# A change to a kernel

A Trainium2 kernel in Tile. Each change is traced through the code before it is run; then its result is given, and at the end why.

## The inputs

The reference program's inputs, by name, type and shape:

~~~text
L0_attn_x: float32 [8, 1024, 256]
L0_attn_W_kv_down: float32 [256, 128]
L0_attn_W_k_up: float32 [128, 256]
L0_attn_W_v_up: float32 [128, 256]
L0_attn_W_q: float32 [256, 256]
L0_attn_W_q_rope: float32 [256, 32]
L0_attn_W_k_rope: float32 [128, 32]
L0_attn_W_o: float32 [256, 256]
L0_ffn_wqkv: float32 [2, 256, 1536]
L0_ffn_q_scale: float32 [2, 64]
L0_ffn_k_scale: float32 [2, 64]
L0_ffn_wo: float32 [2, 512, 256]
L0_ffn_ln_g: float32 [2, 256]
L0_ffn_ln_b: float32 [2, 256]
L0_ffn_w1: float32 [2, 256, 1364]
L0_ffn_b1: float32 [2, 1364]
L0_ffn_w2: float32 [2, 682, 256]
L0_ffn_b2: float32 [2, 256]
~~~

## The kernel

This version passes the check below. Parts that the changes do not touch are left out, as marked.

~~~python
import itertools
import math
from contextlib import ExitStack
import numpy as np
import concourse.bass as bass
import concourse.tile as tile
from concourse import mybir
from concourse._compat import with_exitstack
from concourse.masks import make_identity
F32 = mybir.dt.float32
AF = mybir.ActivationFunctionType
ALU = mybir.AluOpType
AX = mybir.AxisListType
PSUM = bass.MemoryType.PSUM
P = 128
D = 256
T = 1024
NT = T // P
EPS = 1e-5
MASKED = 1e30
TOP = 3e38
NH, HD, DR = 16, 16, 32
NPAIR = NH // 2
KD = HD + DR
VW = HD + 1
SCALE = 1.0 / math.sqrt(HD + DR)
QS = -SCALE
LOW, HIGH = 1e-30, 1e10
TURN = 1e17
DEPTH, HEADS, DH, WINDOW = 2, 8, 64, 128
INNER = HEADS * DH
HID = int(D * 4 * 2 / 3)
HCH = [(i, min(P, HID - i)) for i in range(0, HID, P)]
NHC = len(HCH)
CH = 512
NCH = T // CH
class Evacuate:
    def __init__(self, nc, pattern):
        self.nc, self.pattern, self.n = nc, pattern, 0
    def __call__(self, out, in_):
        to = self.pattern[self.n % len(self.pattern)]
        self.n += 1
        if to == "v":
            self.nc.vector.tensor_copy(out, in_)
        else:
            self.nc.scalar.copy(out, in_)
# ... lines 47 to 74 left out
):
    nc = tc.nc
    B = x.shape[0]
    const = ctx.enter_context(tc.tile_pool(name="const", bufs=1))
    dram = ctx.enter_context(tc.tile_pool(name="dram", bufs=1, space=bass.MemoryType.DRAM))
    ident = const.tile([P, P], F32, name="ident")
    make_identity(nc, ident)
    half = const.tile([P, 16], F32, name="half")
    nc.gpsimd.memset(half, -0.5)
    x2d = [dram.tile([P, NT, D], F32, tag=f"x2d{b}", name=f"x2d{b}") for b in range(B)]
    def rsqrt(out_, in_, n):
        nc.gpsimd.tensor_tensor(out_, in_, half[:, :n], ALU.pow)
    def norm_transposed(xt, dst, off, wide, tag, small, psum, evac, b):
        norm_some(xt, NT, dst, off, wide, tag, small, psum, evac, b)
    def norm_some(xt, n, dst, off, wide, tag, small, psum, evac, b):
        mv = small.tile([P, n, 2], F32, tag="mv", name=f"mv{b}")
        for t in range(n):
            st = small.tile([P, 6], F32, tag="bnst", name=f"bnst{b}_{t}")
            nc.vector.bn_stats(st, xt[:, t, :])
            nc.vector.bn_aggr(mv[:, t, :], st)
        ve = small.tile([P, n], F32, tag="ve", name=f"ve{b}")
        nc.vector.tensor_scalar(ve, mv[:, :, 1], EPS, None, ALU.add)
        rstd = small.tile([P, n], F32, tag="rstd", name=f"rstd{b}")
        rsqrt(rstd, ve, n)
        for g in range(n // 4):
            xn = wide.tile([P, 4, D], F32, tag=tag, name=f"xn{b}_{g}")
# ... lines 101 to 105 left out
            for c in range(2):
                ps = psum.tile([P, 512], F32, tag="mm", name=f"psn{b}_{g}_{c}")
# ... lines 108 to 110 left out
    def mla(ctx: ExitStack, verdict):
        wp = ctx.enter_context(tc.tile_pool(name="w_mla", bufs=1))
        p1 = ctx.enter_context(tc.tile_pool(name="p1", bufs=1))
        even = ctx.enter_context(tc.tile_pool(name="even", bufs=1))
        xp = ctx.enter_context(tc.tile_pool(name="x_mla", bufs=3))
        odd = ctx.enter_context(tc.tile_pool(name="odd", bufs=1))
        late = ctx.enter_context(tc.tile_pool(name="late", bufs=1))
        small = ctx.enter_context(tc.tile_pool(name="small1", bufs=2))
        pscore = ctx.enter_context(tc.tile_pool(name="pscore", bufs=2, space=PSUM))
        pacc = ctx.enter_context(tc.tile_pool(name="pacc", bufs=1, space=PSUM))
        psum = ctx.enter_context(tc.tile_pool(name="psum1", bufs=2, space=PSUM))
        of = (even, odd)
        on_v, on_a = Evacuate(nc, "v"), Evacuate(nc, "a")
        HALF = [slice(n * 512, (n + 1) * 512) for n in range(2)]
        def load_x(b):
            xt = xp.tile([P, NT, D], F32, tag="x", name=f"x{b}")
            for g in range(2):
                nc.sync.dma_start(
                    xt[:, 4 * g : 4 * g + 4, :],
                    x[b, g * 512 : (g + 1) * 512].rearrange("(t p) d -> p t d", p=P),
                )
            return xt
        def times(out, w, rhs, start, stop):
            nc.tensor.matmul(out, w, rhs, start=start, stop=stop)
        def flip(out, t):
            nc.tensor.transpose(out, t, ident)
        first = load_x(0)
        wkvd = wp.tile([P, 2, P], F32, name="wkvd")
        nc.scalar.dma_start(wkvd, W_kv_down.rearrange("(c p) d -> p c d", p=P))
        wqrope = wp.tile([P, 2, DR], F32, name="wqrope")
        wkrope = wp.tile([P, DR], F32, name="wkrope")
        nc.scalar.dma_start(wqrope, W_q_rope.rearrange("(c p) d -> p c d", p=P))
        nc.scalar.dma_start(wkrope, W_k_rope)
        tab = wp.tile([P, 2, T], F32, name="tab")
        nc.scalar.dma_start(tab, rope_tab)
        wqnat = wp.tile([P, 2, D], F32, name="wqnat")
        nc.sync.dma_start(wqnat, W_q.rearrange("(c p) d -> p c d", p=P))
        wknat = wp.tile([P, D], F32, name="wknat")
        nc.sync.dma_start(wknat, W_k_up)
        wv = wp.tile([P, D], F32, name="wv")
        nc.sync.dma_start(wv, W_v_up)
        wout = late.tile([P, 2, D], F32, name="wout")
        nc.sync.dma_start(wout, W_o.rearrange("(c p) d -> p c d", p=P))
        wqr = wp.tile([P, 2, P], F32, name="wqr")
        wkr = wp.tile([P, 1, P], F32, name="wkr")
        HR = DR // 2
# ... lines 157 to 161 left out
        wq = wp.tile([P, 2, 2, 4, 2, HD], F32, name="wq")
        wk = wp.tile([P, 2, 4, 2, HD], F32, name="wk")
        mask = wp.tile([P, 2], F32, name="mask")
# ... lines 165 to 178 left out
        for i in range(2):
            t = of[i].tile([P, NT, NH * VW + 32 - VW], F32, name=f"v{i}")
# ... lines 181 to 183 left out
        ers = [late.tile([P, 1280 + 2048 * c], F32, name=f"er{c}") for c in range(2)]
        most = wp.tile([P, B * 12], F32, name="most")
        least = wp.tile([P, B * 12], F32, name="least")
        class Batch:
            def __init__(self, b):
                self.b = b
                self.sums = {}
            def load(self):
                self.x = load_x(self.b) if self.b else first
            def statistics(self, n, part):
                b = self.b
                if part == 0:
                    if n == 0:
                        self.found = []
                    self.mv = small.tile([P, 4, 2], F32, tag="mv", name=f"mv{b}_{n}")
                mv = self.mv
                st = small.tile([P, 2, 6], F32, tag="bnst", name=f"bnst{b}_{n}_{part}")
# ... lines 201 to 206 left out
                ve = small.tile([P, 4], F32, tag="ve", name=f"ve{b}_{n}")
                nc.vector.tensor_scalar(ve, mv[:, :, 1], EPS, None, ALU.add)
                rstd = small.tile([P, 4], F32, tag="rstd", name=f"rstd{b}_{n}")
                rsqrt(rstd, ve, 4)
                self.found.append((mv, rstd))
            def normalise(self, n, part):
                mv, rstd = self.found[n]
                if part == 0:
                    if n == 0:
                        self.xn = []
                    self.xn.append(p1.tile([P, 4, D], F32, tag="xn", name=f"xn{self.b}_{n}", bufs=3))
                xn = self.xn[n]
                for i in (2 * part, 2 * part + 1):
                    nc.vector.tensor_scalar(
                        xn[:, i, :], self.x[:, 4 * n + i, :], mv[:, i, 0:1], rstd[:, i : i + 1],
                        ALU.subtract, ALU.mult,
                    )
            def turn(self, n):
                if n == 0:
                    self.xnT = p1.tile([P, 2, T], F32, tag="xnT", name=f"xnT{self.b}")
                for c in range(2):
                    ps = psum.tile([P, 512], F32, tag="mm", name=f"psn{self.b}_{n}_{c}")
                    for i in range(4):
                        flip(ps[:, i * P : (i + 1) * P], self.xn[n][:, i, c * P : (c + 1) * P])
                    on_a(self.xnT[:, c, HALF[n]], ps)
            def dense(self, name, ws, rhs, n, c):
                if c == 0:
                    self.sums[name, n] = psum.tile([P, 512], F32, tag="mm", name=f"{name}{self.b}_{n}")
                ps = self.sums[name, n]
                times(ps, ws[c], rhs[c][:, HALF[n]], c == 0, c == len(ws) - 1)
                return self.sums.pop((name, n)) if c == len(ws) - 1 else None
            def down(self, n, c):
                if n == c == 0:
                    self.xnc = [self.xnT[:, 0, :], self.xnT[:, 1, :]]
                    self.ckvT = p1.tile([P, T], F32, tag="ckvT", name=f"ckvT{self.b}")
                ps = self.dense("psc", [wkvd[:, 0, :], wkvd[:, 1, :]], self.xnc, n, c)
                if ps is not None:
                    on_a(self.ckvT[:, HALF[n]], ps)
            def rope_q(self, n, c):
                if n == c == 0:
                    self.rq = p1.tile([P, T], F32, tag="rq", name=f"rq{self.b}")
                ps = self.dense("psrq", [wqr[:, 0, :], wqr[:, 1, :]], self.xnc, n, c)
                if ps is not None:
                    nc.vector.tensor_tensor(self.rq[:, HALF[n]], ps, tab[:, 0, HALF[n]], ALU.mult)
            def rope_k(self, n):
                if n == 0:
                    self.rk = p1.tile([P, T], F32, tag="rk", name=f"rk{self.b}")
                ps = self.dense("psrk", [wkr[:, 0, :]], [self.ckvT], n, 0)
                nc.vector.tensor_tensor(self.rk[:, HALF[n]], ps, tab[:, 1, HALF[n]], ALU.mult)
            def query(self, m, n, c):
                if m == 0 and n == 1 and c == 0:
                    self.q = of[self.b % 2].tile([P, 2, T], F32, tag="q", name=f"q{self.b}")
                ps = self.dense(f"psq{m}_", [wq[:, 0, m, :], wq[:, 1, m, :]], self.xnc, n, c)
                if ps is not None:
                    on_a(self.q[:, m, HALF[n]], ps)
            def keys(self, m, n):
                if n == 0:
                    if m == 0:
                        self.k = []
                    for e in range(2):
                        g = 2 * m + e
                        self.k.append(of[self.b % 2].tile([P, T], F32, tag=f"k{g}", name=f"k{self.b}_{g}"))
                ps = self.dense(f"psk{m}_", [wk[:, m, :]], [self.ckvT], n, 0)
                for e in range(2):
                    nc.scalar.activation(
                        self.k[2 * m + e][:, HALF[n]], ps, AF.Identity, scale=mask[:, e : e + 1]
                    )
            def value(self, g):
                self.v = vs[self.b % 2]
                ps = psum.tile([P, 512], F32, tag="mm", name=f"psv{self.b}_{g}")
                for i in range(2):
                    t = 2 * g + i
                    times(ps[:, i * D : (i + 1) * D], self.ckvT[:, t * P : (t + 1) * P], wv, True, True)
                on_v(
                    self.v[:, 2 * g : 2 * g + 2, : NH * VW].rearrange("p a (h d) -> p a h d", h=NH)[..., :HD],
                    ps.rearrange("p (a h d) -> p a h d", a=2, h=NH),
                )
            def block(self, c, kb):
                q0 = max(c * 512, kb * P)
                w = (c + 1) * 512 - q0
                at = 0
                for i in list(range(4 * c + 1)) + [4 * c + 1, 4 * c + 3, 4 * c + 2]:
                    if i == kb:
                        break
                    at += (c + 1) * 512 - max(c * 512, i * P)
                return q0, w, ers[c][:, at : at + w]
            def rotary(self, c, kb):
                q0, w, er = self.block(c, kb)
                ps = psum.tile([P, 512], F32, tag="mm", name=f"psR{self.b}_{c}_{kb}")
                times(ps[:, :w], self.rk[:, kb * P : (kb + 1) * P], self.rq[:, q0 : q0 + w], True, True)
                n = 12 * self.b + 8 * (1 - c) + kb
                nc.scalar.activation(er, ps[:, :w], AF.Exp, scale=SCALE, accum_out=most[:, n : n + 1])
                nc.vector.tensor_reduce(least[:, n : n + 1], er, AX.X, ALU.min)
                if q0 == kb * P:
                    nc.gpsimd.affine_select(
                        out=er[:, :P], in_=er[:, :P], pattern=[[1, P]],
                        compare_op=ALU.is_ge, fill=0.0, base=0, channel_multiplier=-1,
                    )
            def start(self):
                b = self.b
                self.onat = late.tile([P, NT, NH, HD], F32, tag="onat", name=f"onat{b}")
                self.rs = small.tile([P, NT, NH], F32, tag="rs", name=f"rs{b}")
                self.acc = {}
            def scores(self, key, parts):
                two = [pscore.tile([P, 2, 512], F32, tag="sc", name=f"sc{self.b}_{key}_{i}") for i in range(2)]
# ... lines 312 to 322 left out
                for i, sc in enumerate(two):
                    pt = late.tile([P, 2, 512], F32, tag="pt", name=f"pt{self.b}_{key}_{i}", bufs=6)
                    nc.scalar.activation(pt, sc, AF.Exp, scale=SCALE)
                    pts.append(pt)
                return pts
            def turned(self, parts, pts):
                c, g, kb = parts[0]
                _, w, er = self.block(c, kb)
                if len(parts) == 2 and parts[1][1] == g:
                    er = ers[c][:, sum(512 for i in range(4 * c + 1)) :][:, :512]
                    w = 512
                er = er.unsqueeze(1)
                for pt in pts:
                    t = pt.rearrange("p j (s w) -> p (j s) w", w=w)
                    nc.vector.tensor_tensor(t, t, er.to_broadcast([P, 1024 // w, w]), ALU.mult)
            def values(self, parts, pts):
                lo, ended = 0, []
                for c, g, kb in parts:
                    q0, w, _ = self.block(c, kb)
                    if kb == 0:
                        self.acc[g] = pacc.tile([P, 512], F32, tag=f"acc{g % 2}", name=f"acc{self.b}_{c}_{g}")
# ... lines 344 to 351 left out
                    if kb == 4 * c + 3:
                        oT = late.tile([P, 512], F32, tag="oaT", name=f"oaT{self.b}_{c}_{g}", bufs=2)
# ... lines 354 to 356 left out
            def finished(self, c, g, oT):
                ps = psum.tile([P, 4, 4, 32], F32, tag="mm", name=f"pst{self.b}_{c}_{g}")
                for i in range(4):
                    flip(ps[:, i].rearrange("p h d -> p (h d)"), oT[:, i * P : (i + 1) * P])
                r = self.rs[:, 4 * c : 4 * c + 4, 4 * g : 4 * g + 4]
                nc.vector.reciprocal(r, ps[:, :, :, HD])
                nc.vector.tensor_tensor(
                    self.onat[:, 4 * c : 4 * c + 4, 4 * g : 4 * g + 4, :], ps[:, :, :, :HD],
                    r.unsqueeze(3).to_broadcast([P, 4, 4, HD]), ALU.mult,
                )
            def out_turn(self, t):
                if t == 4:
                    self.oTs, self.adds = {}, {}
                elif t == 0:
                    verdict(self.rs.rearrange("p t h -> p (t h)"), f"a{self.b}")
                ps = psum.tile([P, 4, P], F32, tag="mm", name=f"pso{self.b}_{t}")
                for i in range(4):
                    flat = self.onat[:, t + i // 2].rearrange("p h d -> p (h d)")
                    flip(ps[:, i, :], flat[:, (i % 2) * P : (i % 2 + 1) * P])
                self.oTs[t] = late.tile([P, 4, P], F32, tag="oT", name=f"oT{self.b}_{t}", bufs=2)
                on_a(self.oTs[t], ps)
            def out_add(self, t, i):
                if i == 0:
                    self.adds[t] = psum.tile([P, 2, D], F32, tag="mm", name=f"psx{self.b}_{t}")
                ps = self.adds[t]
                for c in range(2):
                    times(ps[:, i], self.oTs[t][:, 2 * i + c, :], wout[:, c, :], c == 0, c == 1)
                if i == 1:
                    del self.oTs[t], self.adds[t]
                    two = slice(t, t + 2)
                    nc.vector.tensor_tensor(self.x[:, two, :], ps, self.x[:, two, :], ALU.add)
                    nc.sync.dma_start(x2d[self.b][:, two], self.x[:, two, :])
        beside = {}
        def at(step, who, name, *args):
            beside.setdefault(step, []).append((who, name, args))
# ... lines 392 to 431 left out
        def do(b, step, only=(-1, 0, 1)):
            for who, name, args in beside.get(step, []):
                if who in only and 0 <= b + who < B:
                    getattr(batches[b + who], name)(*args)
# ... lines 436 to 444 left out
        E = mybir.EngineType
# ... lines 446 to 465 left out
        ok = small.tile([P, 2, B * 12], F32, tag="okr", name="okr", bufs=1)
        nc.vector.tensor_scalar(ok[:, 0, :], most, TURN, None, ALU.is_le)
        nc.vector.tensor_scalar(ok[:, 1, :], least, 1 / TURN, None, ALU.is_ge)
        verdict.add(ok.rearrange("p m n -> p (m n)"), "turn")
    ST = CH // P
    NF = HID // P
    FULL = NF * P
    REST = HID - FULL
    def local(ctx: ExitStack, verdict):
        wa = ctx.enter_context(tc.tile_pool(name="w_att", bufs=1))
        small = ctx.enter_context(tc.tile_pool(name="small3", bufs=4))
        px = ctx.enter_context(tc.tile_pool(name="l_x", bufs=3))
        pxT = ctx.enter_context(tc.tile_pool(name="l_xT", bufs=2))
        p1 = ctx.enter_context(tc.tile_pool(name="l1", bufs=1))
        p2 = ctx.enter_context(tc.tile_pool(name="l2", bufs=2))
        ppair = [ctx.enter_context(tc.tile_pool(name="pair0", bufs=1, space=PSUM))]
        psum = ctx.enter_context(tc.tile_pool(name="psum3", bufs=2, space=PSUM))
        ppair.append(ctx.enter_context(tc.tile_pool(name="pair1", bufs=1, space=PSUM)))
        pacc = ctx.enter_context(tc.tile_pool(name="pacc3", bufs=1, space=PSUM))
        evac = Evacuate(nc, "a")
        ones = p1.tile([P, 32], F32, name="ones_l")
        nc.gpsimd.memset(ones, 1.0)
        rest_hid = p1.tile([P, CH], F32, name="rest_hid")
        nc.gpsimd.memset(rest_hid, 0.0)
        nc.gpsimd.memset(rest_hid[32:64], 1.0)
        stats = p1.tile([P, 2, B * DEPTH * NT], F32, name="stats")
        xs = [dram.tile([P, NT, D], F32, tag=f"xs{b}", name=f"xs{b}") for b in range(B)]
        ys = [dram.tile([T + 1, D], F32, tag=f"y{i}", name=f"y{i}") for i in range(3)]
        zero = p1.tile([1, P], F32, name="zero")
        nc.gpsimd.memset(zero, 0.0)
        for y in ys:
            nc.sync.dma_start(y[0:1, P:], zero)
        H = DH // 2
        def load_attention(l):
            w = {}
            w["qkv"] = wa.tile([P, 2, 3 * INNER], F32, tag="qkv", name=f"l_qkv{l}")
            nc.sync.dma_start(w["qkv"], wqkv[l].rearrange("(c p) e -> p c e", p=P))
            for name, src in (("cos", xpos_cos), ("sin", xpos_sin)):
                w[name] = wa.tile([P, NT, 2, DH], F32, tag=name, name=f"l_{name}{l}")
                nc.scalar.dma_start(w[name], src)
                f = wa.tile([P, 2, DH], F32, tag=f"f{name}", name=f"l_f{name}{l}")
                for i, sc_ in enumerate((q_scale, k_scale)):
                    if name == "cos":
                        nc.scalar.dma_start(f[:, i, :], sc_[l].partition_broadcast(P))
                    else:
                        nc.scalar.dma_start(f[:, i, :H], sc_[l, H:].partition_broadcast(P))
                        nc.scalar.dma_start(f[:, i, H:], sc_[l, :H].partition_broadcast(P))
                nc.vector.tensor_tensor(
                    w[name], w[name], f.unsqueeze(1).to_broadcast([P, NT, 2, DH]), ALU.mult
                )
            return w
        def load_o(l):
            w = wa.tile([P, 4, D], F32, tag="o", name=f"l_o{l}")
            for g in range(2):
                for j in range(4):
                    h = 4 * g + j
                    nc.sync.dma_start(
                        w[32 * j : 32 * j + 32, 2 * g : 2 * g + 2],
                        wo[l, h * DH : (h + 1) * DH].rearrange("(a p) e -> p a e", a=2),
                    )
            return w
        def load_mlp(l):
            w = {}
            w["1"] = wa.tile([P, 2, 2 * NF + 1, P], F32, tag="1", name=f"l_1{l}")
            w["b1"] = wa.tile([P, 2 * NF + 1], F32, tag="b1", name=f"l_b1{l}")
            w["2"] = wa.tile([P, NF + 1, D], F32, tag="2", name=f"l_2{l}")
            w["gain"] = wa.tile([P, 2], F32, tag="gain", name=f"l_g{l}")
            w["shift"] = wa.tile([P, 2], F32, tag="shift", name=f"l_s{l}")
# ... lines 534 to 563 left out
        def load_x2(b, n):
            xt = p1.tile([P, ST, D], F32, tag="x2", name=f"x2_{b}_{n}")
            nc.sync.dma_start(xt, x2d[b][:, ST * n : ST * n + ST])
            return xt
        def statistics(t, key):
            mv = small.tile([P, ST, 2], F32, tag="mv", name=f"mv{key}")
            for i in range(ST):
                st = small.tile([P, 6], F32, tag="bnst", name=f"bnst{key}_{i}")
                nc.vector.bn_stats(st, t[:, i, :])
                nc.vector.bn_aggr(mv[:, i, :], st)
            ve = small.tile([P, ST], F32, tag="ve", name=f"ve{key}")
            nc.vector.tensor_scalar(ve, mv[:, :, 1], EPS, None, ALU.add)
            rstd = small.tile([P, ST], F32, tag="rstd", name=f"rstd{key}")
            rsqrt(rstd, ve, ST)
            return mv, rstd
        def normalise(t, found):
            mv, rstd = found
            for i in range(ST):
                nc.vector.tensor_scalar(
                    t[:, i, :], t[:, i, :], mv[:, i, 0:1], rstd[:, i : i + 1], ALU.subtract, ALU.mult
                )
        def turn(dst, off, t, key, w=None):
            for c in range(2):
                ps = psum.tile([P, CH], F32, tag="mm", name=f"pst{key}_{c}")
                for i in range(ST):
                    nc.tensor.transpose(ps[:, i * P : (i + 1) * P], t[:, i, c * P : (c + 1) * P], ident)
                if w is None:
                    evac(dst[:, c, off : off + CH], ps)
                else:
                    nc.scalar.activation(
                        dst[:, c, off : off + CH], ps, AF.Identity, scale=w["gain"][:, c : c + 1],
                        bias=w["shift"][:, c : c + 1],
                    )
        def stream(b, l):
            xs_ = px.tile([P, NT, D], F32, tag="xs", name=f"xs{b}_{l}")
# ... lines 599 to 609 left out
            xT = pxT.tile([P, 2, T + 1], F32, tag="xT", name=f"xT{b}_{l}")
# ... lines 611 to 614 left out
        qT = p1.tile([P, 4, T], F32, name="qT")
        pairs = [pool.tile([P, 4, 2 * P], F32, name=f"pair{i}") for i, pool in enumerate(ppair)]
# ... lines 617 to 619 left out
        class Pass:
            def __init__(self, n, l, b, w, x_, xT):
                self.n, self.l, self.b, self.w, self.x_, self.xT = n, l, b, w, x_, xT
                self.y = ys[n % 3]
                self.hs, self.rot, self.vs, self.kTs, self.pts, self.oTs = {}, {}, {}, {}, {}, {}
            def key(self, i):
                return f"{self.b}_{self.l}_{i}"
            def left(self, i):
                return (self.xT[:, 0, 1 + i * P : 1 + (i + 1) * P], self.xT[:, 1, i * P : (i + 1) * P])
            def qk(self, i):
                key, w = self.key(i), self.w
                A, S = w["cos"], w["sin"]
# ... lines 632 to 638 left out
                sq = p1.tile([P, 2, HEADS, DH], F32, tag="sq", name=f"sq{key}")
                nc.scalar.activation(sq, qk, AF.Square)
                t1 = p1.tile([P, 2, HEADS, DH], F32, tag="t1", name=f"t1{key}", bufs=3)
                nc.vector.tensor_tensor(t1, qk, A[:, i].unsqueeze(2).to_broadcast([P, 2, HEADS, DH]), ALU.mult)
                t2 = p1.tile([P, 2, HEADS, DH], F32, tag="t2", name=f"t2{key}")
# ... lines 644 to 648 left out
                ss = small.tile([P, 2, HEADS], F32, tag="ss", name=f"ss{key}")
                nc.vector.tensor_reduce(ss, sq, AX.X, ALU.add)
                nc.vector.tensor_scalar(ss, ss, 1e-24, None, ALU.max)
                rn = small.tile([P, 2, HEADS], F32, tag="rn", name=f"rn{key}")
# ... lines 653 to 656 left out
            def v(self, i):
                key = self.key(i)
                pv = psum.tile([P, INNER], F32, tag="mm", name=f"pv{key}")
                for c in range(2):
                    nc.tensor.matmul(
                        pv, self.left(i)[c], self.w["qkv"][:, c, 2 * INNER :], start=(c == 0), stop=(c == 1)
                    )
                self.vs[i] = p1.tile([P, INNER], F32, tag="v", name=f"v{key}", bufs=6)
                evac(self.vs[i], pv)
            def transposes(self, i, n):
# ... lines 667 to 669 left out
                else:
                    dst = self.kTs[i] = p1.tile([P, 4, P], F32, tag="kT", name=f"kT{key}", bufs=2)
                ps = psum.tile([P, 4, P], F32, tag="mm", name=f"psq{key}_{n}")
# ... lines 673 to 678 left out
            def scores(self, i, g):
# ... lines 680 to 695 left out
                pt = p1.tile([P, 4, 2 * P], F32, tag="pt", name=f"pt{key}", bufs=5)
                nc.scalar.activation(pt[:, :, : n * P], flat[:, :, : n * P], AF.Exp, scale=-1.0)
                nc.gpsimd.affine_select(
                    out=pt[:, :, :P], in_=pt[:, :, :P], pattern=[[0, 4], [1, P]],
# ... lines 700 to 707 left out
            def values(self, i, turn):
                vs, pts = self.vs, self.pts
                if turn == 0:
                    self.o = pacc.tile([P, 2, 4, P], F32, tag="acc", name=f"o{self.key(i)}")
# ... lines 712 to 733 left out
            def divide(self, i):
                key, oTs, o = self.key(i), self.oTs, self.o
                s = o[:, :, 2, :]
                rs = p2.tile([P, 2, P], F32, tag="lrs", name=f"rs{key}")
                nc.vector.reciprocal(rs, s)
                if i % 2 == 0:
                    oTs[i // 2] = p2.tile([P, 4, 2 * P], F32, tag="oT", name=f"oT{key}")
# ... lines 741 to 747 left out
            def output(self, n):
# ... lines 749 to 751 left out
                ps = psum.tile([P, 2, D], F32, tag="mm", name=f"psw{key}_{n}")
# ... lines 753 to 764 left out
                if o == 0:
                    self.hs[m - 1] = p2.tile([P, ST, D], F32, tag="h", name=f"h{key}_{m - 1}")
# ... lines 767 to 772 left out
        def look_at_chunk(k):
            if k < len(chunks):
                n, m = chunks[k]
                found[k] = statistics(made[n].hs[m], f"h{made[n].key(m)}")
        def norm_chunk(k):
            if k < len(chunks):
                n, m = chunks[k]
                normalise(made[n].hs[m], found.pop(k))
        def turn_chunk(k, w):
            if k < len(chunks):
                n, m = chunks[k]
                ds[k] = p2.tile([P, 2, CH], F32, tag="d", name=f"d{made[n].key(m)}")
                turn(ds[k], 0, made[n].hs.pop(m), f"h{made[n].key(m)}", w)
        def mlp():
# ... lines 787 to 793 left out
            for k, (q, n) in enumerate(chunks):
# ... lines 795 to 797 left out
                def up(i):
                    ps = psum.tile([P, CH], F32, tag="mm", name=f"ag{key}_{i}")
                    for c in range(2):
                        nc.tensor.matmul(ps, w["1"][:, c, i, :], d[:, c, :], start=(c == 0), stop=(c == 1))
                    return ps
                hid = p1.tile([P, NF, CH], F32, tag="hid", name=f"hid{key}")
                for i in range(NF):
                    gate = up(2 * i + 1)
                    a = up(2 * i)
                    ge = p2.tile([P, CH], F32, tag="ge", name=f"ge{key}_{i}")
                    nc.scalar.activation(ge, gate, AF.Gelu, bias=w["b1"][:, 2 * i + 1 : 2 * i + 2])
                    nc.vector.scalar_tensor_tensor(
                        hid[:, i, :], a, w["b1"][:, 2 * i : 2 * i + 1], ge, ALU.add, ALU.mult
# ... lines 811 to 813 left out
                ge = p2.tile([P, CH], F32, tag="ge", name=f"ge{key}_{NF}")
                last = slice(2 * NF, 2 * NF + 1)
                nc.scalar.activation(
                    ge[:REST], both[64 : 64 + REST], AF.Gelu, bias=w["b1"][64 : 64 + REST, last]
                )
                nc.vector.scalar_tensor_tensor(
# ... lines 820 to 825 left out
                for g in range(ST // 2):
                    two = slice(ST * n + 2 * g, ST * n + 2 * g + 2)
                    ps = psum.tile([P, 2, D], F32, tag="mm", name=f"psy{key}_{g}")
# ... lines 829 to 850 left out
        LAG = 11
        windows = len(passes) * NT
        streams = {}
        def ahead(n):
            if n < len(passes):
                l, b = passes[n]
                if n not in streams:
                    streams[n] = stream(b, l)
                return next(streams[n])
# ... lines 860 to 866 left out
        def each(step, name, back, *args):
            j = step - back
            if 0 <= j < windows:
                n, i = divmod(j, NT)
                getattr(made[n], name)(i, *args)
        E = mybir.EngineType
        with tc.manual_schedule(engines={E.PE, E.DVE, E.Activation, E.Pool}):
            for step in range(windows + LAG):
                n, i = divmod(step, NT)
                if step < windows and i == 0:
                    l, b = passes[n]
                    if n and b == 0:
                        o = w["o"]
                        w = load_attention(l)
                        w["o"] = o
                    made[n] = Pass(n, l, b, w, *ready.pop(n))
                late = step < windows and n and i == 0 and b == 0
                attend = step < windows and not late
                end = windows + 2 <= step < windows + 4
                each(step, "transposes", 2, 0)
                each(step, "values", 4, 0)
                each(step, "scores", 3, 0)
                each(step, "transposes", 2, 1)
                if attend:
                    each(step, "qk", 0)
                else:
                    for _ in range(1 + end):
                        next(units, None)
                each(step, "scores", 3, 1)
                each(step, "values", 4, 1)
                if attend:
                    each(step, "v", 0)
                    if step >= LAG:
                        next(units, None)
                j = step - 6
                if 0 <= j < windows and j % 2 == 0:
                    made[j // NT].output(j % NT // 2)
                elif 0 <= j < windows - 1 and (j + 1) % (B * NT) == 0:
                    w["o"] = load_o(passes[(j + 1) // NT][0])
                if step >= LAG - 2 and not end:
                    next(units, None)
                if late:
                    each(step, "qk", 0)
                    each(step, "v", 0)
                if i >= NT - 5 and step < windows:
                    got = ahead(n + 1)
                    if got:
                        ready[n + 1] = got
            for _ in units:
                pass
        ok = p1.tile([P, 2, B * DEPTH * NT], F32, name="okl")
        for m, top in enumerate((HIGH, 1 / LOW)):
            nc.vector.tensor_scalar(ok[:, m, :], stats[:, m, :], top, None, ALU.is_le)
        verdict.add(ok.rearrange("p m n -> p (m n)"), "local")
    def general_mla(ctx: ExitStack):
        wp = ctx.enter_context(tc.tile_pool(name="w_mla", bufs=1))
        xp = ctx.enter_context(tc.tile_pool(name="x_mla", bufs=2))
        p1 = ctx.enter_context(tc.tile_pool(name="p1", bufs=1))
        p2 = ctx.enter_context(tc.tile_pool(name="p2", bufs=2))
        small = ctx.enter_context(tc.tile_pool(name="small1", bufs=4))
        psum = ctx.enter_context(tc.tile_pool(name="psum1", bufs=3, space=PSUM))
        evac = Evacuate(nc, "va")
        def load_x(b):
            xt = xp.tile([P, NT, D], F32, tag="x", name=f"x{b}")
            for g in range(2):
                nc.sync.dma_start(
                    xt[:, 4 * g : 4 * g + 4, :],
                    x[b, g * 512 : (g + 1) * 512].rearrange("(t p) d -> p t d", p=P),
                )
            return xt
        xt = load_x(0)
        wkvd = wp.tile([P, 2, P], F32, name="wkvd")
        nc.sync.dma_start(wkvd, W_kv_down.rearrange("(c p) d -> p c d", p=P))
        wqa = wp.tile([P, 2, P], F32, name="wqa")
        wqb = wp.tile([P, 2, P], F32, name="wqb")
        wka = wp.tile([P, P], F32, name="wka")
        wkb = wp.tile([P, P], F32, name="wkb")
        wq = wp.tile([P, 2, NPAIR, P], F32, name="wq")
        wk = wp.tile([P, NPAIR, P], F32, name="wk")
        for t in (wqa, wqb, wka, wkb, wq, wk):
            nc.gpsimd.memset(t, 0.0)
        HR = DR // 2
# ... lines 949 to 970 left out
        cosT = wp.tile([P, T], F32, name="cosT")
        nc.sync.dma_start(cosT, rope_cos)
        sinT = wp.tile([P, T], F32, name="sinT")
        nc.sync.dma_start(sinT, rope_sin)
        wv = wp.tile([P, D], F32, name="wv")
        nc.sync.dma_start(wv, W_v_up)
        wout = wp.tile([P, 2, D], F32, name="wout")
        nc.sync.dma_start(wout, W_o.rearrange("(c p) d -> p c d", p=P))
        mask = wp.tile([P, T], F32, name="mask")
# ... lines 980 to 984 left out
        def rope(dst, wa, wb, rhs, scale, name):
            k = len(rhs)
            for n in range(2):
                cols = slice(n * 512, (n + 1) * 512)
                parts = []
                for w, tab, s in ((wa, cosT, "a"), (wb, sinT, "b")):
                    ps = psum.tile([P, 512], F32, tag="mm", name=f"ps{name}{s}{n}")
                    for c in range(k):
                        nc.tensor.matmul(ps, w[c], rhs[c][:, cols], start=(c == 0), stop=(c == k - 1))
                    r = p2.tile([P, 512], F32, tag=f"rope{s}", name=f"r{name}{s}{n}", bufs=1)
# ... lines 995 to 997 left out
        for b in range(B):
            xnT = p2.tile([P, 2, T], F32, tag="xnT", name=f"xnT{b}")
            norm_transposed(xt, xnT, 0, p2, "xn", small, psum, evac, f"a{b}")
            ckvT = p2.tile([P, T], F32, tag="ckvT", name=f"ckvT{b}")
            for n in range(2):
                cols = slice(n * 512, (n + 1) * 512)
                ps = psum.tile([P, 512], F32, tag="mm", name=f"psc{b}_{n}")
# ... lines 1005 to 1007 left out
            rq = p2.tile([P, T], F32, tag="rq", name=f"rq{b}")
            rope(rq, [wqa[:, 0, :], wqa[:, 1, :]], [wqb[:, 0, :], wqb[:, 1, :]],
                 [xnT[:, 0, :], xnT[:, 1, :]], QS, f"q{b}_")
            rk = p2.tile([P, T], F32, tag="rk", name=f"rk{b}")
            rope(rk, [wka], [wkb], [ckvT], 1.0, f"k{b}_")
            v = p2.tile([P, NT, D], F32, tag="v", name=f"v{b}")
            for g in range(NT // 2):
                ps = psum.tile([P, 512], F32, tag="mm", name=f"psv{b}_{g}")
# ... lines 1016 to 1022 left out
            onat = p1.tile([P, NT, D], F32, tag="onat", name=f"onat{b}")
            for pr in range(NPAIR):
                qp = p2.tile([P, T], F32, tag="qp", name=f"qp{b}_{pr}")
                kp = p2.tile([P, T], F32, tag="kp", name=f"kp{b}_{pr}")
                for n in range(2):
                    cols = slice(n * 512, (n + 1) * 512)
                    ps = psum.tile([P, 512], F32, tag="mm", name=f"psk{b}_{pr}_{n}")
                    nc.tensor.matmul(ps, wk[:, pr, :], ckvT[:, cols], start=True, stop=True)
                    nc.vector.tensor_tensor(kp[:, cols], ps, rk[:, cols], ALU.add)
                    ps = psum.tile([P, 512], F32, tag="mm", name=f"psq{b}_{pr}_{n}")
# ... lines 1033 to 1037 left out
                acc = psum.tile([P, NT, 2, HD], F32, tag="acc", name=f"acc{b}_{pr}", bufs=1)
                sums = small.tile([P, NT, 2], F32, tag="sums", name=f"sums{b}_{pr}")
                for qt in range(NT):
                    nk = (qt + 1) * P
                    scs = []
                    for j in range(2):
                        rows = slice(64 * j, 64 * j + KD)
                        sc = psum.tile([P, T], F32, tag="big", name=f"sc{b}_{pr}_{qt}_{j}", bufs=2)
# ... lines 1046 to 1051 left out
                    for j, sc in enumerate(scs):
                        h = 2 * pr + j
                        key = f"{b}_{h}_{qt}"
                        pt = p2.tile([P, T], F32, tag="p", name=f"p{key}", bufs=3)
                        low = small.tile([P, 1], F32, tag="low", name=f"low{key}")
# ... lines 1057 to 1060 left out
                        nc.scalar.activation(
                            pt[:, :nk], pt[:, :nk], AF.Exp, bias=low, scale=-1.0,
                            accum_out=sums[:, qt, j : j + 1],
                        )
                        for g0 in range(0, qt + 1, 4):
                            g1 = min(qt + 1, g0 + 4)
                            ps = psum.tile([P, 512], F32, tag="mm", name=f"pst{key}_{g0}")
# ... lines 1068 to 1072 left out
                            pT = p2.tile([P, 512], F32, tag="pT", name=f"pT{key}_{g0}", bufs=4)
# ... lines 1074 to 1079 left out
                rs = small.tile([P, NT, 2], F32, tag="rs", name=f"rs{b}_{pr}")
# ... lines 1081 to 1085 left out
            for t in range(NT):
                ps = psum.tile([P, 512], F32, tag="mm", name=f"pso{b}_{t}")
                for c in range(2):
                    nc.tensor.transpose(ps[:, c * P : (c + 1) * P], onat[:, t, c * P : (c + 1) * P], ident)
                oT = p2.tile([P, 2, P], F32, tag="oT", name=f"oT{b}_{t}")
                evac(oT.rearrange("p c t -> p (c t)"), ps[:, :D])
                ps = psum.tile([P, 512], F32, tag="mm", name=f"psx{b}_{t}")
# ... lines 1093 to 1098 left out
    def load_layer(l, wf):
        w = {}
        w["qkv"] = wf.tile([P, 2, 3 * INNER], F32, name=f"wqkv{l}")
        w["o"] = wf.tile([P, INNER // P, D], F32, name=f"wo{l}")
        w["1"] = wf.tile([P, 2, 2 * HID], F32, name=f"w1_{l}")
        w["2"] = wf.tile([P, NHC, D], F32, name=f"w2_{l}")
# ... lines 1105 to 1111 left out
        w["g"] = wf.tile([P, 2], F32, name=f"lng{l}")
        w["b"] = wf.tile([P, 2], F32, name=f"lnb{l}")
        w["b2"] = wf.tile([P, 2], F32, name=f"b2_{l}")
        w["b1"] = wf.tile([P, 2, NHC], F32, name=f"b1_{l}")
# ... lines 1116 to 1128 left out
    def load_tables(wf, tmp):
        raw = {}
        for name, src in (("cos", xpos_cos), ("sin", xpos_sin)):
            raw[name] = tmp.tile([P, NT, 2, DH], F32, name=f"x{name}")
            nc.sync.dma_start(raw[name], src)
        H = DH // 2
        for l in range(DEPTH):
            s = tmp.tile([P, 2, DH], F32, name=f"sc{l}")
            r = tmp.tile([P, 2, DH], F32, name=f"scr{l}")
# ... lines 1138 to 1141 left out
            for name, f in (("cos", s), ("sin", r)):
                W[l][name] = wf.tile([P, NT, 2, DH], F32, name=f"{name}{l}")
# ... lines 1144 to 1146 left out
    def general_local(ctx: ExitStack):
        p1 = ctx.enter_context(tc.tile_pool(name="f1", bufs=1))
        p2 = ctx.enter_context(tc.tile_pool(name="f2", bufs=2))
        p3 = ctx.enter_context(tc.tile_pool(name="f3", bufs=3))
        small = ctx.enter_context(tc.tile_pool(name="small2", bufs=4))
        psum = ctx.enter_context(tc.tile_pool(name="psum2", bufs=3, space=PSUM))
        evac = Evacuate(nc, "va")
        mask = p1.tile([P, 2, WINDOW], F32, name="mask2")
# ... lines 1155 to 1163 left out
        ones = p1.tile([P, P], F32, name="ones")
        nc.gpsimd.memset(ones, 1.0)
        mean = p1.tile([P, P], F32, name="mean")
        nc.gpsimd.memset(mean, 1.0 / D)
        def load_x2(b):
            xt = p2.tile([P, NT, D], F32, tag="x2", name=f"x2_{b}")
            nc.sync.dma_start(xt, x2d[b])
            return xt
        def stream(name):
            t = p3.tile([P, 2, T + 1], F32, tag="xT", name=name)
            nc.gpsimd.memset(t[:, 1, 0:1], 0.0)
            return t
        def window(l, b, w, xT, before):
            key = f"{b}_{l}_{w}"
            A, S = W[l]["cos"], W[l]["sin"]
            lhs = (xT[:, 0, 1 + w * P : 1 + (w + 1) * P], xT[:, 1, w * P : (w + 1) * P])
            qk = psum.tile([P, 2, HEADS, DH], F32, tag="big", name=f"qk{key}", bufs=2)
# ... lines 1181 to 1186 left out
            pv = psum.tile([P, INNER], F32, tag="mm", name=f"pv{key}")
# ... lines 1188 to 1191 left out
            v = p3.tile([P, INNER], F32, tag="v", name=f"v{key}")
            evac(v, pv)
            qn = p2.tile([P, 2, HEADS, DH], F32, tag="qn", name=f"qn{key}")
            nc.scalar.activation(qn, qk, AF.Square)
            ss = small.tile([P, 2, HEADS], F32, tag="ss", name=f"ss{key}")
            nc.vector.tensor_reduce(ss, qn, AX.X, ALU.add)
            nc.vector.tensor_scalar(ss, ss, 1e-24, None, ALU.max)
            rn = small.tile([P, 2, HEADS], F32, tag="rn", name=f"rn{key}")
            rsqrt(rn.rearrange("p i h -> p (i h)"), ss.rearrange("p i h -> p (i h)"), 2 * HEADS)
            nc.vector.tensor_tensor(qn, qk, rn.unsqueeze(3).to_broadcast([P, 2, HEADS, DH]), ALU.mult)
            rot = p2.tile([P, 2, HEADS, DH], F32, tag="rot", name=f"rot{key}")
# ... lines 1203 to 1205 left out
            t2 = p1.tile([P, 2, HEADS, DH], F32, tag="t2", name=f"t2{key}")
            H = DH // 2
# ... lines 1208 to 1214 left out
            for i, pool in ((0, p2), (1, p3)):
                ps = psum.tile([P, 4, P], F32, tag="mm", name=f"psq{key}_{i}")
# ... lines 1217 to 1219 left out
                t = pool.tile([P, 4, P], F32, tag="qT" if i == 0 else "kT", name=f"qkT{key}_{i}")
# ... lines 1221 to 1226 left out
            acc = psum.tile([P, HEADS, DH], F32, tag="acc", name=f"acc{key}", bufs=1)
            sums = small.tile([P, HEADS], F32, tag="wsums", name=f"sums{key}")
            for g in range(2):
                sc = psum.tile([P, 4, 2, WINDOW], F32, tag="big", name=f"sc{key}_{g}", bufs=2)
                pt = p2.tile([P, 4, 2, WINDOW], F32, tag="p", name=f"p{key}_{g}")
                for i in range(4):
# ... lines 1233 to 1238 left out
                    low = small.tile([P, 1], F32, tag="wlow", name=f"low{key}_{h}")
# ... lines 1240 to 1243 left out
                    nc.scalar.activation(
                        pt[:, i, first:], pt[:, i, first:], AF.Exp, bias=low, scale=-1.0,
                        accum_out=sums[:, h : h + 1],
                    )
                per = 4 // len(blocks)
                for i0 in range(0, 4, per):
                    ps = psum.tile([P, 4, P], F32, tag="mm", name=f"pst{key}_{g}_{i0}")
# ... lines 1251 to 1253 left out
                    pT = p3.tile([P, 4, P], F32, tag="pT", name=f"pT{key}_{g}_{i0}")
# ... lines 1255 to 1261 left out
            rs = small.tile([P, HEADS], F32, tag="wrs", name=f"rs{key}")
            nc.vector.reciprocal(rs, sums)
            o = p1.tile([P, HEADS, DH], F32, tag="o", name=f"o{key}")
            nc.vector.tensor_tensor(o, acc, rs.unsqueeze(2).to_broadcast([P, HEADS, DH]), ALU.mult)
            return (kT, v), o.rearrange("p h d -> p (h d)")
        def attention(l, b, xT):
            xA = stream(f"xA{b}_{l}")
            kv = None
            for n in range(NCH):
                oT = p1.tile([P, 4, CH], F32, tag="oT", name=f"oT{b}_{l}_{n}")
                for i in range(CH // P):
                    kv, o = window(l, b, n * (CH // P) + i, xT, kv)
                    ps = psum.tile([P, 4, P], F32, tag="mm", name=f"pso{b}_{l}_{n}_{i}")
# ... lines 1275 to 1278 left out
                for m in range(2):
                    ps = psum.tile([P, CH], F32, tag="mm", name=f"psw{b}_{l}_{n}_{m}")
# ... lines 1281 to 1287 left out
        def mlp(l, b, xA):
            xM = stream(f"xM{b}_{l}")
            w = W[l]
            for n in range(NCH):
                key = f"{b}_{l}_{n}"
                h = (xA[:, 0, 1 + n * CH : 1 + (n + 1) * CH], xA[:, 1, n * CH : (n + 1) * CH])
                mu = psum.tile([P, CH], F32, tag="mm", name=f"mu{key}")
                for c in range(2):
                    nc.tensor.matmul(mu, mean, h[c], start=(c == 0), stop=(c == 1))
                d = p1.tile([P, 2, CH], F32, tag="d", name=f"d{key}")
                dd = p1.tile([P, 2, CH], F32, tag="t2", name=f"dd{key}")
# ... lines 1299 to 1301 left out
                var = psum.tile([P, 4], F32, tag="mm", name=f"var{key}")
# ... lines 1303 to 1308 left out
                ve = small.tile([P, 4], F32, tag="wve", name=f"ve{key}")
                nc.vector.tensor_scalar(ve, var, EPS, None, ALU.add)
                rstd = small.tile([P, 4], F32, tag="wrstd", name=f"rstd{key}")
                rsqrt(rstd, ve, 4)
                diag = p1.tile([P, 4, P], F32, tag="o", name=f"diag{key}")
                for t in range(4):
                    nc.vector.tensor_scalar(diag[:, t, :], ident, rstd[:, t : t + 1], None, ALU.mult)
                rb = psum.tile([P, CH], F32, tag="mm", name=f"rb{key}")
# ... lines 1317 to 1322 left out
                hid = p1.tile([P, NHC, CH], F32, tag="hid", name=f"hid{key}")
                for i, (h0, m) in enumerate(HCH):
                    ag = psum.tile([P, 2, CH], F32, tag="big", name=f"ag{key}_{i}", bufs=2)
# ... lines 1326 to 1331 left out
                    ge = p2.tile([P, CH], F32, tag="ge", name=f"ge{key}_{i}")
                    nc.scalar.activation(ge[:m], ag[:m, 1, :], AF.Gelu, bias=w["b1"][:m, 1, i : i + 1])
                    nc.vector.scalar_tensor_tensor(
                        hid[:m, i, :], ag[:m, 0, :], w["b1"][:m, 0, i : i + 1], ge[:m], ALU.add, ALU.mult
                    )
                cols = slice(1 + n * CH, 1 + (n + 1) * CH)
                for o in range(2):
                    ps = psum.tile([P, CH], F32, tag="mm", name=f"psy{key}_{o}")
# ... lines 1340 to 1349 left out
        for b in range(B):
# ... lines 1351 to 1355 left out
            for g in range(NT // 2):
                ps = psum.tile([P, 2, D], F32, tag="mm", name=f"psf{b}_{g}")
# ... lines 1358 to 1373 left out
    good = const.tile([P, 16], F32, name="good")
    nc.gpsimd.memset(good, 1.0)
    class Verdict:
        def __init__(self):
            self.n = 0
        def add(self, ok, name):
            nc.vector.tensor_reduce(good[:, self.n : self.n + 1], ok, AX.X, ALU.min)
            self.n += 1
        def __call__(self, r, name):
            ok = const.tile([P, r.shape[1]], F32, tag="ok", name=f"ok{name}", bufs=1)
            nc.vector.tensor_scalar(ok, r, LOW, None, ALU.is_ge)
            nc.vector.scalar_tensor_tensor(ok, r, HIGH, ok, ALU.is_le, ALU.mult)
            self.add(ok, name)
# ... lines 1387 to 1391 left out
    bad = const.tile([P, 1], F32, name="bad")
    nc.vector.tensor_reduce(bad, good, AX.X, ALU.min)
    nc.vector.tensor_scalar(bad, bad, -1.0, 1.0, ALU.mult, ALU.add)
    column = const.tile([P, 1], F32, name="column")
    nc.gpsimd.memset(column, 1.0)
    count = const.tile([1, 1], mybir.dt.int32, name="count")
    with tc.tile_pool(name="psum_v", bufs=1, space=PSUM) as psum:
        ps = psum.tile([1, 1], F32, name="psbad")
# ... lines 1400 to 1402 left out
    with tc.If(taken > 0):
        with ExitStack() as one:
            general_mla(one)
        with ExitStack() as weights:
            for l in range(DEPTH):
                load_layer(l, weights.enter_context(tc.tile_pool(name=f"w_ffn{l}", bufs=1)))
            tables = weights.enter_context(tc.tile_pool(name="tables", bufs=1))
            with tc.tile_pool(name="rawtables", bufs=1) as tmp:
# ... lines 1411 to 1438 left out
_INS = [
# ... lines 1440 to 1444 left out
def _build(inputs):
# ... lines 1446 to 1448 left out
    for name, a in [(n, inputs[n]) for n in _INS] + list(_tables().items()):
        a = np.ascontiguousarray(a)
        arrays[f"in_{name}_dram"] = a
        args.append(
            nc.dram_tensor(f"in_{name}_dram", a.shape, mybir.dt.from_np(a.dtype), kind="ExternalInput").ap()
        )
    shape = arrays["in_L0_attn_x_dram"].shape
    args.append(nc.dram_tensor("out_0_dram", shape, F32, kind="ExternalOutput").ap())
# ... lines 1457 to 1459 left out
def kernel(**inputs):
    from concourse.bass_utils import run_bass_kernel_spmd as run
    nc, arrays = _build(inputs)
    r = run(nc, [arrays], core_ids=[0])
    return r.results[0]["out_0_dram"]
~~~

## The check

Each version is built for the chip and then run in the instruction-level simulator with its race detector on. The run must end, and the outputs must be finite and agree with the reference within bounds. A version can fail by a data race, a semaphore race, a deadlock, NaN or inf, wrong values, a read of memory that it has not written, or a refusal by the build. The simulator fills memory that was never written with NaN and refuses most reads of bytes that still belong to an earlier tile. Tile gives a tile its slot at its first write; tiles of one tag take their slots in the order in which the code first writes them, while other ready work may be reordered; a deadlock over slots is found when the kernel is built.

## Change 1, to the kernel above

~~~diff
--- before.py
+++ after.py
@@ -491,6 +491,8 @@
         stats = p1.tile([P, 2, B * DEPTH * NT], F32, name="stats")
         xs = [dram.tile([P, NT, D], F32, tag=f"xs{b}", name=f"xs{b}") for b in range(B)]
         ys = [dram.tile([T + 1, D], F32, tag=f"y{i}", name=f"y{i}") for i in range(3)]
+        spot = p1.tile([1, 1], F32, name="spot")
+        nc.gpsimd.memset(spot, 0.0)
         zero = p1.tile([1, P], F32, name="zero")
         nc.gpsimd.memset(zero, 0.0)
         for y in ys:
@@ -893,6 +895,7 @@
                     for _ in range(1 + end):
                         next(units, None)
                 each(step, "scores", 3, 1)
+                nc.scalar.activation(spot, spot, AF.Gelu)
                 each(step, "values", 4, 1)
                 if attend:
                     each(step, "v", 0)
@@ -905,6 +908,7 @@
                     w["o"] = load_o(passes[(j + 1) // NT][0])
                 if step >= LAG - 2 and not end:
                     next(units, None)
+                nc.scalar.activation(spot, spot, AF.Exp)
                 if late:
                     each(step, "qk", 0)
                     each(step, "v", 0)
~~~

### Trace

1. The diff, in order.
   - Hunk 1: allocates `spot`, a [1, 1] F32 SBUF tile in `p1` (bufs=1) under its own tag, and clears it with `nc.gpsimd.memset(spot, 0.0)`.
   - Hunk 2: adds `nc.scalar.activation(spot, spot, AF.Gelu)` on every step, between `each(step, "scores", 3, 1)` and `each(step, "values", 4, 1)`.
   - Hunk 3: adds `nc.scalar.activation(spot, spot, AF.Exp)` on every step, after the `next(units, None)` of `if step >= LAG - 2 and not end:`.
   - No PSUM bank, explicit semaphore or existing tile is named by any of them.

2. Space and name. `spot` holds 4 bytes on one partition, plus padding; the neighbouring `zero` [1, P] needs 512 bytes. The growth is far too small to matter unless the pool is full to the byte, and that total cannot be formed from the printed lines. In `local` no other tile is printed with the name `spot`, so its slot has a single tenant for the whole pool. No later tile waits for that slot. This closes.

3. Operand legality. ScalarE reads and writes SBUF. The call passes bare tiles, in the same form as `nc.scalar.activation(pt, sc, AF.Exp, scale=SCALE)`. Input and output are the same single element with the same pattern, so no partial overlap arises. Gelu and Exp are both listed ScalarE functions. They sit in different table sets by the Trainium skill's ScalarE page, which also says the compiler places a load before each activation that needs one. The alternation therefore costs time, not the wrong table.

4. First read: who writes the bytes? Pool's memset of `spot` comes before the loop, and the first Gelu reads it on ScalarE. That is a cross-engine dependency on a named tile, so Tile records it and emits the wait. The first value read is 0.0, not fill. No unwritten read follows.

5. Is the in-place chain ordered? Each activation reads what the previous one wrote, all on ScalarE. Tile tracks every access to `spot` and generates the semaphores. A stale read would need an unrecorded dependency, and both operands are declared. No race follows.

6. Could the added instructions block the manual schedule? `tc.manual_schedule(engines={E.PE, E.DVE, E.Activation, E.Pool})` fixes ScalarE's order as written. Hunk 2 sits after the Exp work of `scores` and before `values`. Hunk 3 comes after the unit's work. Each new instruction waits only on the previous writer of `spot`: the memset, or an earlier ScalarE instruction. Neither depends on anything later, so no cycle can form through them.

7. Values carried: is `spot` reset between steps? The only memset is outside the loop, and both activations write back to `spot`. The value is therefore a recurrence, x becomes exp(gelu(x)):
   - step 0: gelu(0) = 0; exp(0) = 1.
   - step 1: gelu(1) = 0.841; exp gives 2.32.
   - step 2: gelu(2.32) is about 2.30; exp gives about 9.9.
   - step 3: gelu(9.9) is about 9.9; exp gives about 2e4.
   - step 4: gelu(2e4) is about 2e4; exp(2e4) exceeds fp32's maximum near 3.4e38, so the result is inf.

8. Does the loop reach step 4? `windows = len(passes) * NT` with NT = 8, and the loop runs `range(windows + LAG)` with LAG = 11. Even one pass gives 19 steps. `passes` itself is unprinted, but any pass at all suffices. Both activations stand outside every `if`, so steps 0 to 4 all execute them. Spline error of a few hundred ULP cannot alter this growth.

9. Middle and last trips. From step 5, Gelu reads inf and returns inf, or NaN if computed as a product with zero; Exp of inf is inf. The last step leaves a nonfinite value in `spot`.

10. Does the value reach an output? No printed line besides the two activations and the memset uses `spot`. `verdict.add(ok..., "local")` reads `stats`, and the DMA for row 0 of `ys` reads `zero`. The result tensor should thus keep its values. The nonfinite number is intermediate only, and the failure rests on the simulator objecting to inf produced on the way. The printed check text requires finite outputs outright; the Trainium skill does not say how an intermediate overflow is treated.

11. Weighing. Ordering, slots, space, operand rules and first read all close. One fault is certain on every schedule: Exp overflows on the fifth step because `spot` feeds itself without a reset. Nothing else precedes it. The forecast is inf on the way, with some chance that an unused infinity is tolerated and the outputs agree.

Verdict before the run: it produces NaN or inf (chance of passing: 17 in 100).

### Result

The version produced NaN or inf.

~~~text
NonfiniteError: dt.float32@spot_8356_set:[[1, 1], [1, 1]]_acted has 1 nonfinite elements, 100%
~~~

## Trying a fix

Steps 7 and 8 found it: the one nonfinite element of `spot_8356`, float32 [1, 1], 100%, is that recurrence's overflow. A repair can cut the feedback; reading `zero`, cleared and never rewritten in print, does so at both activations without another tile.

~~~diff
--- before.py
+++ after.py
@@ -896,5 +896,5 @@
                         next(units, None)
                 each(step, "scores", 3, 1)
-                nc.scalar.activation(spot, spot, AF.Gelu)
+                nc.scalar.activation(spot, zero[:, :1], AF.Gelu)
                 each(step, "values", 4, 1)
                 if attend:
@@ -909,5 +909,5 @@
                 if step >= LAG - 2 and not end:
                     next(units, None)
-                nc.scalar.activation(spot, spot, AF.Exp)
+                nc.scalar.activation(spot, zero[:, :1], AF.Exp)
                 if late:
                     each(step, "qk", 0)
~~~

Every Gelu now gives 0 and every Exp gives 1, whatever the step. `zero` is written by Pool before the loop and otherwise only read by DMAs, so Tile has one write to wait for. No space is added. Successive writes of `spot` stay on ScalarE in program order. What remains is a fault later than the fifth step that the early stop hid; nothing printed points to one. Chance of passing: 92 in 100.

The patched version passed the check.

The run confirms that reading `zero` removes the fault and that no later one stops the check; the patched version was not run on a chip. The patch cures the recurrence and keeps both activations on every step; it gives up only the passing of one activation's result to the next, which no other printed line uses. `nc.gpsimd.memset(spot, 0.0)` now initialises a value that no printed line reads, so by the printed code it could go (not run). The two replaced lines were tested only together, and the run does not show what table loads follow.

## Why change 1 failed

The rule that decides the case comes from the check's text, NaN or inf, and from the run: a nonfinite result of an activation on the way is refused even where no output uses it. Before the change, no printed activation of this loop took its own earlier result as input.

On a chip the same overflow is likely, but no printed line other than the memset and the two activations touches `spot`, so by the code the outputs would not be spoiled; only the checker objects (not run).

The trace in hindsight. The forecast of the trace was right, and steps 7 and 8 decided it. The end of step 9, Gelu of inf and the last step's value, is a guess that the run did not reach, and its NaN by "a product with zero" has no ground: Gelu weights a large positive input by about 1, not by zero. The doubt left in step 10, whether an unused intermediate infinity is tolerated, is settled for an activation's result: the simulator refuses it.

To carry over. When a dummy activation is put inside a loop to act on a scratch tile, check whether it writes its own input, and if so iterate everything that writes the tile from the initial value over the trips of the loop, since this check refuses an activation's inf result even where no output uses it.
